# A change to a kernel

A Trainium2 kernel in raw Bass. Each change is traced through the code before it is run; then its result is given, and at the end why.

## The inputs

From the reference program:

~~~python
kernel_name = 'mk_vit_tower_cls_d2_tok_img512_r4_559c61'
~~~

The reference program's inputs, by name, type and shape:

~~~text
x: float32 [8, 32, 32, 29]
cls_tok: float32 [1, 1, 128]
L0_tok_W: float32 [29, 128]
L0_attn_Wq: float32 [128, 512]
L0_attn_Wk: float32 [128, 512]
L0_attn_Wv: float32 [128, 1024]
L0_attn_Wo: float32 [1024, 128]
L0_attn_bo: float32 [128]
L0_attn_gamma: float32 [128]
L0_attn_beta: float32 [128]
L0_ffn_W_q: float32 [128, 1024]
L0_ffn_keys: float32 [8, 64, 2, 64]
L0_ffn_down_embed: float32 [16384, 128]
L0_ffn_up_embed: float32 [16384, 128]
L1_attn_kernel: float32 [3, 128, 128]
L1_ffn_r_w1: float32 [128, 32]
L1_ffn_r_b1: float32 [32]
L1_ffn_r_w2: float32 [32, 3]
L1_ffn_r_b2: float32 [3]
L1_ffn_wq0: float32 [128, 128]
L1_ffn_wk0: float32 [128, 128]
L1_ffn_wv0: float32 [128, 128]
L1_ffn_wo0: float32 [128, 128]
L1_ffn_wq1: float32 [128, 128]
L1_ffn_wk1: float32 [128, 64]
L1_ffn_wv1: float32 [128, 64]
L1_ffn_wo1: float32 [128, 128]
L1_ffn_wq2: float32 [128, 128]
L1_ffn_wk2: float32 [128, 16]
L1_ffn_wv2: float32 [128, 16]
L1_ffn_wo2: float32 [128, 128]
~~~

## The kernel

This version passes the check below. Parts that the changes do not touch are left out, as marked.

~~~python
import math
from contextlib import ExitStack
import numpy as np
import concourse.bass as bass
from concourse import mybir
FP32 = mybir.dt.float32
I32 = mybir.dt.int32
FR = mybir.dt.float32r
ALU = mybir.AluOpType
ACT = mybir.ActivationFunctionType
AX = mybir.AxisListType.X
ds = bass.ds
B = 8
SEQ = 1025
F = 29
D = 128
H0, K0 = 8, 64
NE_HEADS, NKEYS, DKEY, TOPK = 8, 64, 64, 16
H1, K1 = 8, 16
KV_OPTS = (8, 4, 1)
RH = D // 4
T = 114
NT = 9
SP = T * NT
CH = 342
NC = SP // CH
LAST = SEQ - (NT - 1) * T
BANK = 512
RUN = [TOPK // (i + 1) for i in range(TOPK)]
START = [sum(RUN[:i]) for i in range(TOPK)]
NCAND = sum(RUN)
SINGLES = next(i for i in range(TOPK) if RUN[i] == 1)
REMOVED = -3.0e38
TH = NT * NE_HEADS
UNITS = H0 * NT
CHUNKS = H0 * NC
RANK0 = 2048
LN_EPS = 1e-5
POST_EPS = 1e-6
MASKED = -1.0e9
def lookahead_jobs():
    jobs = [(-1, 0, kind, 0, c) for kind in "qkv" for c in range(NC)]
    for s in range(UNITS + 9):
        head, r = s // NT, s % NT
        if s >= 8 and (s - 8) % 3 == 0 and (s - 8) // 3 < CHUNKS:
            jobs.append((s, 0, "o", (s - 8) // 3 // NC, (s - 8) // 3))
        if head + 1 < H0:
# ... lines 48 to 53 left out
JOBS = lookahead_jobs()
def jobs_at(slot, place):
    return [i for i, job in enumerate(JOBS) if job[:2] == (slot, place)]
def splits_before(i):
    return sum(job[2] != "o" for job in JOBS[:i])
def splits_through(kind, head):
    return splits_before(max(i for i, job in enumerate(JOBS) if job[2:4] == (kind, head))) + 1
def job_bank(i):
    return i % 8 if i < 3 * NC else 7
def vit_kernel(nc, x, cls_tok, W, Wq, Wk, Wv, Wo, bo, gamma, beta, W_q, keys, down, up, qkv,
               r_w1, r_b1, r_w2, r_b2, wq, wk, wv, wo, pe, out):
    ctx = ExitStack()
    with ctx:
        def sb(name, shape, dt=FP32):
            return ctx.enter_context(nc.sbuf_tensor(name, shape, dt))
        def signal(name):
            return ctx.enter_context(nc.semaphore(name))
        ps = ctx.enter_context(nc.psum_tensor("ps", [128, 8 * BANK], FP32))
        def banks(first, n, p, w):
            return ps[0:p, first * BANK:(first + n) * BANK].rearrange("p (n w) -> p n w", n=n)[:, :, 0:w]
# ... lines 74 to 108 left out
        xn = sb("xn", [T, NT, D])
# ... lines 110 to 122 left out
        WIDE = 17424
        arena_words = WIDE + 2 * NT * CH + 4
        arena = nc.lookup_mloc(sb("arena", [128, arena_words])).addr
        def place(name, word, shape, dt=FP32):
            word = (word + 7) // 8 * 8
            words = (math.prod(shape[1:]) + 7) // 8 * 8
            assert word + words <= arena_words
            return nc.alloc_sbuf_tensor_at(name, shape, dt, offset=arena + 4 * word), word + words
# ... lines 131 to 180 left out
        STAGES = ("first", "lookup", "second", "last")
# ... lines 182 to 247 left out
        QUADS = 2 * NC * NT
        LOOK_STEP = QUADS // NT
# ... lines 250 to 261 left out
        NLOAD = [0]
        block = ctx.enter_context(nc.Block())
        def end_round(eng, go):
            eng.drain().then_inc(arrived, 1)
            eng.wait_ge(go, 1)
            eng.sem_clear(go)
        @block.sync
        def _(sp):
            def load(dst, src):
                NLOAD[0] += 16
                sp.dma_start(dst, src).then_inc(loaded, 16)
# ... lines 273 to 310 left out
            def load_image(b):
                xb = xs[ds(b, 1), :, :].rearrange("b s f -> (b s) f")
                sp.dma_start(xin[1:T, 0, :], xb[0:T - 1, :]).then_inc(x_loaded, 16)
                sp.dma_start(xin[:, 1:NT - 1, :], xb[T - 1:T * (NT - 1) - 1, :]
                             .rearrange("(t p) f -> p t f", p=T)).then_inc(x_loaded, 16)
                sp.dma_start(xin[0:LAST, NT - 1, :], xb[T * (NT - 1) - 1:SEQ - 1, :]).then_inc(x_loaded, 16)
            def finish(b):
                sp.wait_ge(round_done, 1)
                ob = out[ds(b, 1), :, :].rearrange("b s d -> (b s) d")
                sp.dma_start(ob[0:T * (NT - 1), :].rearrange("(t p) d -> p t d", p=T),
                             y[:, 0:NT - 1, :]).then_inc(stored, 16)
                sp.dma_start(ob[T * (NT - 1):SEQ, :], y[0:LAST, NT - 1, :]).then_inc(stored, 16)
            def next_round():
                sp.wait_ge(arrived, 4)
                sp.sem_clear(range(in_round[0].num, in_round[-1].num + 1))
                for go in (go_pool, go_act, go_dve, go_pe):
                    sp.sem_inc(go, 1)
# ... lines 328 to 343 left out
        NL = NLOAD[0]
        @block.gpsimd
        def _(pool):
# ... lines 347 to 365 left out
            nc.gpsimd.iota(rank_i[:], pattern=[[-T, NT]], base=RANK0,
                           channel_multiplier=-1).then_inc(pool_setup, 1)
            def one_round(new, old):
                done = [0]
                def link(ins):
                    done[0] += 1
                    ins.then_inc(pool_seq, 1)
                    pool.wait_ge(pool_seq, done[0])
                if old:
# ... lines 375 to 382 left out
                    nc.gpsimd.memset(v2[:, :, :, K1:K1 + 1], 1.0).then_inc(pads_zero, 1)
                for t in range(NT + 2 if new else 0):
                    if t < NT:
                        pool.wait_ge(top_ready, t + 1)
# ... lines 387 to 420 left out
        def _(act):
            def copy(dst, src):
                return nc.scalar.activation(dst, src, ACT.Copy)
            def one_round(new, old):
                def normed_T(k):
                    act.wait_ge(xnT_ps[k], 1)
                    copy((xnT_look if k == 1 else xnT)[:].rearrange("p (c w) -> p c w", c=NC),
                         banks(0, 3, D, CH)).then_inc(xnT_ready[k], 1)
                def result_chunk(gc):
                    g, c = gc // NC, gc % NC
                    act.wait_ge(pv3_quad, (gc + 1) * NT)
                    copy(o2T[:, g, CH * c:CH * (c + 1)], ps[:, 4 * BANK:4 * BANK + CH]).then_inc(o3_sb, 1)
                def look_exp(t):
                    act.wait_ge(logit_ready, t + 1)
                    nc.scalar.activation(prob[:, t % 4, :, :], prob[:, t % 4, :, :], ACT.Exp).then_inc(cexp_done, 1)
                def look_hidden():
                    act.wait_ge(hexp_ps, 1)
                    nc.scalar.activation(hexp[:], ps[0:T, 7 * BANK:7 * BANK + NT * NCAND].rearrange(
                        "p (t c) -> p t c", t=NT), ACT.Gelu).then_inc(gelu_done, 1)
                def first_half():
# ... lines 441 to 443 left out
                    def high_part(i):
                        _, _, kind, head, c = JOBS[i]
                        act.wait_ge(job_ps, splits_before(i) + 1)
                        bank = ps[:, job_bank(i) * BANK:(job_bank(i) + 1) * BANK]
                        if kind == "v":
                            copy(v_high[:, head % 2, 3 * c:3 * c + 3, :].rearrange("p t d -> p (t d)"),
                                 bank[0:T, 0:3 * D]).then_inc(high_done, 1)
                        else:
                            dst = q_parts if kind == "q" else k_high
                            copy(dst[:, head % 2, CH * c:CH * (c + 1)], bank[:, 0:CH]).then_inc(high_done, 1)
                    for i in jobs_at(-1, 0):
                        high_part(i)
                    for s in range(UNITS + 9):
# ... lines 457 to 471 left out
                        c = (s - 7) // 3
                        if (s - 7) % 3 == 0 and 0 <= c < CHUNKS:
                            act.wait_ge(pv_done, c + 1)
                            if c >= 2:
# ... lines 476 to 480 left out
                        if 0 <= u < UNITS:
                            c, j = u // 3, u % 3
                            act.wait_ge(probT_ps, u + 1)
                            if j == 0 and c >= 2:
                                act.wait_ge(pv_done, c - 1)
                            dst = pt_high[:, c % 2, :].rearrange("p (i k q) -> p i k q", i=NC, k=3)
                            copy(dst[:, :, :, T * j:T * (j + 1)],
                                 banks(3, 3, T, CH).rearrange("p i (k q) -> p i k q", k=3)).then_inc(probT_high, 1)
                def second_half():
# ... lines 490 to 493 left out
                    for t in range(NT):
# ... lines 495 to 497 left out
                        nc.scalar.activation(mring[:, t % 2, 0:SEQ], ps[0:T, 0:SEQ], ACT.Exp,
                                             bias=rowmax[:, t:t + 1], scale=1.0,
                                             accum_out=rowsum[:, t:t + 1]).then_inc(p1_ready, 1)
                    if new:
                        normed_T(1)
                    normed_T(3)
                    act.wait_ge(route_in, 1)
                    nc.scalar.activation(small[0:1, 16:19], small[0:1, 13:16], ACT.Exp,
                                         accum_out=small[0:1, 19:20]).then_inc(route_exp, 1)
                    if new:
                        look_hidden()
                    for i in range(8):
# ... lines 510 to 515 left out
                        else:
                            nc.scalar.activation(dst, banks(3, 3, D, CH), ACT.Identity,
                                                 bias=mark[:, 2:3], scale=1.0).then_inc(q2_act, 1)
                if new:
                    first_half()
                if old:
# ... lines 522 to 525 left out
                for m in range(QUADS + LOOK_STEP):
                    if old and m < QUADS:
                        kk = LAST if m % NT == NT - 1 else T
                        for n in (2 * m, 2 * m + 1):
                            act.wait_ge(s3_ps, n + 1)
                            if n >= 4:
                                act.wait_ge(pv3_quad, n // 2 - 1)
                            nc.scalar.activation(p2[0:kk, n % 4, :, :], banks(2 * (n % 2), 2, kk, CH),
                                                 ACT.Exp).then_inc(p3_ready, 1)
                    if old and m > 0 and m % NT == 0 and m <= QUADS:
                        result_chunk(m // NT - 1)
                    if new and m > LOOK_STEP and m % LOOK_STEP == 2:
                        look_exp(m // LOOK_STEP - 1)
                if new:
                    act.wait_ge(wexpT_ps, 1)
                    copy(wexpT.rearrange("p (c w) -> p c w", c=NC), banks(3, 3, NCAND, CH)).then_inc(wexpT_sb, 1)
                end_round(act, go_act)
            one_round(True, False)
            with act.Fori(1, B) as b:
                one_round(True, True)
            one_round(False, True)
        @block.vector
        def _(dve):
            dve.wait_ge(pool_setup, 2)
            nc.vector.tensor_copy(rank[:], rank_i[:])
            nc.vector.memset(small[:, 0:1], 1.0)
            nc.vector.memset(small[:, 1:2], 0.0)
            nc.vector.reduce_max(mark[:], marks[:].rearrange("p n j c -> p n (j c)"),
                                 axis=AX).then_inc(dve_setup, 1)
            dve.wait_ge(dve_setup, 1)
            nc.vector.tensor_scalar(q_sign[:], mark[:, 0:1], -1.0, None, ALU.mult)
            nc.vector.tensor_tensor(k_sign[:], mark[:, 2:3], mark[:, 1:2], ALU.subtract).then_inc(dve_setup, 1)
            dve.wait_ge(dve_setup, 2)
            dve.wait_ge(setup_T, 1)
            nc.vector.tensor_copy(big[:, 2048:3072], ps[:, 0:1024])
            nc.vector.tensor_copy(big[:, 3072:3584], ps[:, 1024:1536])
            nc.vector.tensor_copy(w_down[:], ps[:, 1536:1536 + NCAND]).then_inc(setup_copied, 1)
            dve.wait_ge(setup_sim, 1)
            nc.vector.tensor_copy(w_sim[:], ps[:, 4 * BANK:6 * BANK]).then_inc(setup_done, 1)
            def one_round(new, old):
                done = [0]
                def link(ins):
                    done[0] += 1
                    ins.then_inc(dve_seq, 1)
                    dve.wait_ge(dve_seq, done[0])
                def stats_of(src):
                    for t in range(NT):
                        last = nc.vector.bn_stats(stats[:, t, :], src[:, t, :])
                    link(last)
                def rstd(eps):
                    for t in range(NT):
                        last = nc.vector.bn_aggr(mv[:, t, :], stats[:, t, :])
                    link(last)
                    r, a, c, v = (rst[:, i, :] for i in range(4))
                    link(nc.vector.tensor_scalar_add(v, mv[:, :, 1], eps))
                    link(nc.vector.tensor_scalar(r.bitcast(I32), v.bitcast(I32), -0.5, 1597463007.0,
                                                 ALU.mult, ALU.add))
                    for _ in range(3):
                        link(nc.vector.tensor_tensor(a, r, r, ALU.mult))
                        link(nc.vector.scalar_tensor_tensor(c, a, -0.5, v, ALU.mult, ALU.mult))
                        link(nc.vector.scalar_tensor_tensor(r, c, 1.5, r, ALU.add, ALU.mult))
                def rstd_of(src, eps):
                    stats_of(src)
                    rstd(eps)
                def normalise(dst, src):
                    for t in range(NT):
                        last = nc.vector.tensor_scalar(dst[:, t, :], src[:, t, :], mv[:, t, 0:1],
                                                       rst[:, 0, t:t + 1], ALU.subtract, ALU.mult)
                    return last
                def over_tiles(v):
                    return v[:].rearrange("p (a n) -> p a n", a=1).broadcast_to([T, NT, D])
                def wide(v):
                    return v[:].rearrange("p (c j) d -> p c (j d)", c=NC)
                def row_max(first, dst):
                    return nc.vector.tensor_reduce(dst, ps[0:T, first:first + SEQ], axis=AX, op=ALU.max, negate=True)
                def y_free():
                    dve.wait_ge(stored, 32)
                    dve.sem_clear(stored)
                def first_half():
                    dve.wait_ge(tok_ready, 1)
                    dve.wait_ge(cls_loaded, 32)
                    link(nc.vector.tensor_tensor(wide(h_new), banks(3, 3, T, 3 * D), wide(base), ALU.add))
                    rstd_of(h_new, LN_EPS)
                    normalise(xn, h_new).then_inc(xn_ready[0], 1)
                    dve.wait_ge(xn_ready[0], 1)
                    if old:
                        y_free()
                    nc.vector.tensor_tensor(y[:], xn[:], over_tiles(bo_t), ALU.add)
                    def rest(i):
                        _, _, kind, head, c = JOBS[i]
                        dve.wait_ge(high_done, splits_before(i) + 1)
                        bank = ps[:, job_bank(i) * BANK:(job_bank(i) + 1) * BANK]
                        if kind == "v":
                            src = v_high[:, head % 2, 3 * c:3 * c + 3, :].rearrange("p t d -> p (t d)")
                            dst = v_rest[:, head % 2, 3 * c:3 * c + 3, :].rearrange("p t d -> p (t d)")
                            whole = bank[0:T, 0:3 * D]
                        else:
                            part = slice(CH * c, CH * (c + 1))
                            rows = slice(K0, 2 * K0) if kind == "q" else slice(0, 2 * K0)
                            src = (q_parts if kind == "q" else k_high)[rows, head % 2, part]
                            dst = (q_parts if kind == "q" else k_rest)[rows, head % 2, part]
                            whole = bank[rows, 0:CH]
                        nc.vector.tensor_tensor(dst, whole, src.bitcast(FP32), ALU.subtract).then_inc(rest_done, 1)
                    for i in jobs_at(-1, 0):
                        rest(i)
                    for s in range(UNITS + 9):
                        for i in jobs_at(s, 0):
                            if JOBS[i][2] != "o":
                                rest(i)
                        c = (s - 8) // 3
                        if (s - 8) % 3 == 0 and 0 <= c < CHUNKS:
                            link(nc.vector.reciprocal(rrec[:, 3 * c:3 * c + 3], rowsum[:, 3 * c:3 * c + 3]))
                            dve.wait_ge(oproj_done, c + 1)
                            for j in range(3):
                                t = (3 * c + j) % NT
                                last = nc.vector.scalar_tensor_tensor(
                                    y[:, t, :], ps[0:T, 7 * BANK + j * D:7 * BANK + (j + 1) * D],
                                    rrec[:, 3 * c + j:3 * c + j + 1], y[:, t, :], ALU.mult, ALU.add)
                            last.then_inc(y_added, 1)
                        if s < UNITS:
                            dve.wait_ge(score_sb, s + 1)
                            if s >= 3:
                                dve.wait_ge(probT_ps, s - 2)
                            link(nc.vector.tensor_scalar(mring[:, s % 3, 0:SEQ], ring[:, s % 3, 0:SEQ], 0.0,
                                                         MASKED * math.sqrt(K0), ALU.is_equal, ALU.mult))
                            nc.vector.tensor_tensor_reduce(
                                out=mring[:, s % 3, 0:SEQ], in0=ring[:, s % 3, 0:SEQ], in1=mring[:, s % 3, 0:SEQ],
                                scale=-1.0 / math.sqrt(K0), scalar=3.0e38, op0=ALU.add, op1=ALU.min,
                                accum_out=rowmax[:, s:s + 1]).then_inc(masked, 1)
                        for i in jobs_at(s, 1):
                            rest(i)
                        u = s - 2
                        if 0 <= u < UNITS:
                            c, j = u // 3, u % 3
                            dve.wait_ge(probT_high, u + 1)
                            part = (slice(0, T), slice(None), slice(None), slice(T * j, T * (j + 1)))
                            high = pt_high[:, c % 2, :].bitcast(FP32).rearrange("p (i k q) -> p i k q", i=NC, k=3)
                            dst = pt_rest[:, c % 2, :].rearrange("p (i k q) -> p i k q", i=NC, k=3)
                            nc.vector.tensor_tensor(dst[part],
                                                    banks(3, 3, T, CH).rearrange("p i (k q) -> p i k q", k=3),
                                                    high[part], ALU.subtract).then_inc(probT_sb, 1)
                        if old and s == UNITS:
                            stats_of(h)
                        elif old and s == UNITS + 1:
                            rstd(LN_EPS)
                        elif old and s == UNITS + 2:
                            normalise(xn, h).then_inc(xn_ready[2], 1)
                result_parts = (
                    lambda: (dve.wait_ge(y_added, CHUNKS), stats_of(y)),
                    lambda: rstd(POST_EPS),
                    lambda: link(normalise(y, y)),
                    lambda: (link(nc.vector.tensor_tensor(y[:], y[:], over_tiles(gamma_t), ALU.mult)),
                             link(nc.vector.tensor_tensor(y[:], y[:], over_tiles(beta_t), ALU.add))),
                    lambda: link(nc.vector.tensor_tensor(h_new[:], h_new[:], y[:], ALU.add)),
                    lambda: stats_of(h_new),
                    lambda: rstd(LN_EPS),
                    lambda: normalise(xn, h_new).then_inc(xn_ready[1], 1))
                def second_half():
                    if not new:
                        rstd_of(h, LN_EPS)
                        normalise(xn, h).then_inc(xn_ready[2], 1)
                    dve.wait_ge(q1_ps, 2)
                    nc.vector.tensor_copy(k1T.rearrange("p (c w) -> p c w", c=NC), banks(3, 3, D, CH)).then_inc(q1_dve, 1)
                    dve.wait_ge(q1_dve, 1)
                    nc.vector.reduce_sum(small[:, 6:7], k1T[:, 0:SEQ], axis=AX).then_inc(ksum_ready, 1)
                    dve.wait_ge(q1_ps, 3)
                    nc.vector.tensor_copy(v1.rearrange("p (c j) d -> p c (j d)", c=NC),
                                          banks(0, 3, T, 3 * D)).then_inc(q1_dve, 1)
                    dve.wait_ge(rs_ps, 1)
                    rs, eq = small[0:T, 20:20 + NT], small[0:T, 30:30 + NT]
                    link(nc.vector.memset(rs, -3.0e38))
                    nc.vector.tensor_scalar(rs[:, 0:NT - 1], ps[0:T, 6 * BANK:6 * BANK + NT - 1], -1.0, None, ALU.mult)
                    link(nc.vector.tensor_scalar(rs[0:LAST, NT - 1:NT], ps[0:LAST, 6 * BANK + NT - 1:6 * BANK + NT],
                                                 -1.0, None, ALU.mult))
                    nc.vector.reduce_max(small[0:T, 2:3], rs, axis=AX).then_inc(rs_part, 1)
                    dve.wait_ge(rs_all, 1)
                    link(nc.vector.scalar_tensor_tensor(eq, rs, small[0:T, 4:5], rank[:], ALU.is_equal, ALU.mult))
                    nc.vector.reduce_max(small[0:T, 3:4], eq, axis=AX).then_inc(rs_part, 1)
                    dve.wait_ge(rs_all, 2)
                    link(nc.vector.tensor_tensor(small[0:T, 7:8], small[0:T, 5:6], small[0:T, 1:2], ALU.subtract))
                    link(nc.vector.scalar_tensor_tensor(small[0:T, 1:2], small[0:T, 7:8], small[0:T, 0:1],
                                                        small[0:T, 1:2], ALU.mult, ALU.add))
                    nc.vector.memset(small[0:T, 0:1], 0.0)
                    keep = small[0:T, 40:40 + NT]
                    link(nc.vector.tensor_scalar(keep, rank[:], small[0:T, 1:2], None, ALU.not_equal))
                    for s in range(NT + 2):
                        if s < NT:
                            dve.wait_ge(s1_ps, s + 1)
                            row_max(0, rowmax[:, s:s + 1]).then_inc(s1_max, 1)
                        u = s - 1
                        if 0 <= u < NT:
                            dve.wait_ge(p1T_ps, u + 1)
                            if u >= 2:
                                dve.wait_ge(o1_ps, u - 1)
                            nc.vector.tensor_copy(pt1[:, u % 2, :, :].rearrange("p (i k) q -> p i (k q)", i=NC),
                                                  banks(3, 3, T, CH)).then_inc(p1T_sb, 1)
                        u = s - 2
                        if 0 <= u < NT:
                            link(nc.vector.reciprocal(rrec[:, u:u + 1], rowsum[:, u:u + 1]))
                            link(nc.vector.tensor_tensor(rrec[:, u:u + 1], rrec[:, u:u + 1], keep[:, u:u + 1], ALU.mult))
                            dve.wait_ge(o1_ps, u + 1)
                            nc.vector.scalar_tensor_tensor(
                                h[:, u, :], ps[0:T, (6 + u % 2) * BANK:(6 + u % 2) * BANK + D], rrec[:, u:u + 1],
                                h[:, u, :], ALU.mult, ALU.add).then_inc(o1_read, 1)
                        if new and s < len(result_parts):
                            if s == len(result_parts) - 1:
                                dve.wait_ge(xnT_ps[2], 1)
                            result_parts[s]()
                    dve.wait_ge(o1_read, NT)
                    rstd_of(h, LN_EPS)
                    if new:
                        dve.wait_ge(xnT_ps[1], 1)
                    normalise(xn, h).then_inc(xn_ready[3], 1)
                    dve.wait_ge(xnT_ready[3], 1)
                    link(nc.vector.reduce_sum(small[:, 8:9], xnT[:, 0:SEQ], axis=AX))
                    nc.vector.tensor_scalar(small[:, 9:10], small[:, 8:9], 1.0 / SEQ, None, ALU.mult).then_inc(mean_ready, 1)
                    dve.wait_ge(r1_ps, 1)
                    nc.vector.tensor_scalar(small[0:RH, 10:11], ps[0:RH, 6 * BANK:6 * BANK + 1], rb1[:], 0.0,
                                            ALU.add, ALU.max).then_inc(r1_ready, 1)
                    dve.wait_ge(r2_ps, 1)
                    lg, ex, oh = small[0:1, 13:16], small[0:1, 16:19], small[0:1, 50:53]
                    link(nc.vector.tensor_tensor(lg, ps[0:1, 7 * BANK:7 * BANK + 3], rb2[:], ALU.add))
                    link(nc.vector.reduce_max(small[0:1, 12:13], lg, axis=AX))
                    nc.vector.tensor_scalar(lg, lg, small[0:1, 12:13], None, ALU.subtract).then_inc(route_in, 1)
                    dve.wait_ge(route_exp, 1)
                    link(nc.vector.reciprocal(small[0:1, 11:12], small[0:1, 19:20]))
                    link(nc.vector.tensor_scalar(lg, ex, small[0:1, 11:12], None, ALU.mult))
                    link(nc.vector.reduce_max(small[0:1, 12:13], lg, axis=AX))
                    link(nc.vector.tensor_scalar(oh, lg, small[0:1, 12:13], None, ALU.is_equal))
                    link(nc.vector.tensor_tensor(small[0:1, 54:55], oh[:, 0:1], oh[:, 1:2], ALU.mult))
                    link(nc.vector.tensor_tensor(oh[:, 1:2], oh[:, 1:2], small[0:1, 54:55], ALU.subtract))
                    link(nc.vector.tensor_tensor(small[0:1, 55:56], oh[:, 0:1], oh[:, 1:2], ALU.add))
                    nc.vector.tensor_scalar(oh[:, 2:3], small[0:1, 55:56], -1.0, 1.0, ALU.mult,
                                            ALU.add).then_inc(onehot, 1)
                    dve.wait_ge(onehot_ps, 1)
                    link(nc.vector.tensor_copy(small[:, 57:60], ps[:, 6 * BANK:6 * BANK + 3]))
                    wf = [(w_sel[:], w_all), (wo_sel[:].rearrange("p g n -> p (g n)"), wo_all)]
                    for i in range(3):
                        for dst, src in wf:
                            w = src[:, i, :] if src is w_all else src[:, i, :, :].rearrange("p g n -> p (g n)")
                            s = small[:, 57 + i:58 + i]
                            if i == 0:
                                last = nc.vector.tensor_scalar(dst, w, s, None, ALU.mult)
                            else:
                                last = nc.vector.scalar_tensor_tensor(dst, w, s, dst, ALU.mult, ALU.add)
                        link(last)
                    for n, scale in enumerate((1.0 / math.sqrt(K1), 1.0)):
                        src = w_sel[:, D * n:D * (n + 1)].rearrange("p (h a c) -> p h a c", h=H1, a=1)
                        last = nc.vector.tensor_scalar(w_thrice[:, n, :, 0:3, :], src.broadcast_to([D, H1, 3, K1]),
                                                       scale, None, ALU.mult)
                    last.then_inc(wsel_ready, 1)
                    for i in range(8):
                        dve.wait_ge(q2_act, i + 1)
                        dst = (q4 if i % 2 == 0 else k4)[:, i // 2, :].rearrange("p (c w) -> p c w", c=NC)
                        nc.vector.scalar_tensor_tensor(
                            dst, qk_high[:, i % 2, :].bitcast(FP32).rearrange("p (c w) -> p c w", c=NC),
                            (q_sign if i % 2 == 0 else k_sign)[:], banks(3 * (i % 2), 3, D, CH),
                            ALU.mult, ALU.add).then_inc(q2_dve, 1)
                    dve.wait_ge(pads_zero, 2)
                    dve.wait_ge(q2_ps, 9)
                    for c in range(NC):
                        last = nc.vector.tensor_copy(
                            v2[:, 3 * c:3 * c + 3, :, 0:K1],
                            ps[0:T, c * BANK:c * BANK + 3 * D].rearrange("p (t h c) -> p t h c", t=3, h=H1))
                    last.then_inc(q2_dve, 1)
                    for n in range(PASS1):
                        dve.wait_ge(s2_ps, n + 1)
                        row_max(4 * BANK * (n % 2), rowmax[:, n:n + 1]).then_inc(s2_max, 1)
                    dve.wait_ge(s2_max, PASS1)
                    link(nc.vector.tensor_copy(max_high[:], rowmax[:]))
                    heads = mpad[:].rearrange("p g t (j m) -> p (g t j) m", j=2)
                    nc.vector.tensor_copy(heads[:, :, 3 * K1], max_high[:].bitcast(FP32))
                    nc.vector.tensor_tensor(heads[:, :, 3 * K1 + 1], rowmax[:], max_high[:].bitcast(FP32),
                                            ALU.subtract).then_inc(m_ready, 1)
                    for g in range(4):
                        dve.wait_ge(mT_ps, g + 1)
                        nc.vector.tensor_tensor(q4[:, g, :].rearrange("p (c w) -> p c w", c=NC),
                                                banks(3 * (g % 2), 3, D, CH),
                                                q4[:, g, :].bitcast(FP32).rearrange("p (c w) -> p c w", c=NC),
                                                ALU.add).then_inc(q2_shift, 1)
                def best_of_sides(t):
                    dve.wait_ge(sim_ps, t + 1)
                    sims = ps[0:T, 6 * BANK:8 * BANK].rearrange("p (g k) -> p g k", k=NKEYS)
                    tt = top[:, t % 2, :, :, :].rearrange("p s h k -> p (s h) k")
                    for g in range(2 * NE_HEADS):
                        last = nc.vector.max(tt[:, g, 0:8], sims[:, g, :])
                    link(last)
                    for g in range(2 * NE_HEADS):
                        last = nc.vector.match_replace(simw[:, g, :], tt[:, g, 0:8], sims[:, g, :], REMOVED)
                    last.then_inc(sim_read, 1)
                    dve.wait_ge(sim_read, t + 1)
                    for g in range(2 * NE_HEADS):
                        last = nc.vector.max(tt[:, g, 8:16], simw[:, g, :])
                    last.then_inc(top_ready, 1)
                def mark_best(t):
                    dve.wait_ge(cand_ready, t + 1)
                    for half in range(2):
                        src = (cand if half == 0 else left)[:, t % 2, :, :]
                        places = slice(8 * half, 8 * half + 8)
                        for g in range(NE_HEADS):
                            last = nc.vector.max(best[:, t % 2, g, places], src[:, g, :])
                        link(last)
                        for g in range(NE_HEADS):
                            last = nc.vector.match_replace(left[:, t % 2, g, :], best[:, t % 2, g, places],
                                                           src[:, g, :], REMOVED)
                        if half == 0:
                            link(last)
                    last.then_inc(marked, 1)
                def weight_sums(t):
                    g = slice(NE_HEADS * t, NE_HEADS * (t + 1))
                    dve.wait_ge(weighed, t + 1)
                    link(nc.vector.reduce_sum(rowsum[:, g], prob[:, t % 4, :, :], axis=AX))
                    nc.vector.reciprocal(rrec[:, g], rowsum[:, g]).then_inc(wsum_ready, 1)
                def over_heads(t):
                    dve.wait_ge(wnorm_ready, t + 1)
                    return nc.vector.reduce_sum(wexp[:, t, :], prob[:, t % 4, :, :].rearrange("p h c -> p c h"),
                                                axis=AX)
                def normalise_chunk(n):
                    g, c = n // NC, n % NC
                    dve.wait_ge(sum_ps, n + 1)
                    recip = stage[:, SP:SP + CH]
                    link(nc.vector.reciprocal(recip, ps[:, 5 * BANK:5 * BANK + CH]))
                    nc.vector.tensor_tensor(o2T[:, g, CH * c:CH * (c + 1)], o2T[:, g, CH * c:CH * (c + 1)],
                                            recip, ALU.mult).then_inc(o3_norm, 1)
                if new:
                    first_half()
                else:
                    y_free()
                if old:
                    second_half()
                else:
                    for part in result_parts:
                        part()
                chunks = 0
                for t in range(NT + 3):
                    if new:
                        if t < NT:
                            best_of_sides(t)
                        if 0 <= t - 1 < NT:
                            mark_best(t - 1)
                        if 0 <= t - 2 < NT:
                            weight_sums(t - 2)
                        if t - 3 >= 0:
                            last = over_heads(t - 3)
                    while old and chunks < 2 * NC and (NT * (chunks + 1) + LOOK_STEP - 1) // LOOK_STEP <= t:
                        normalise_chunk(chunks)
                        chunks += 1
                if new:
                    link(last)
                    dve.wait_ge(gelu_done, 1)
                    nc.vector.tensor_tensor(wexp[:], wexp[:], hexp[:], ALU.mult).then_inc(wexp_ready, 1)
                if old:
                    dve.wait_ge(y2_ps, 1)
                    nc.vector.tensor_tensor(wide(y), banks(0, 3, T, 3 * D), wide(h), ALU.add).then_inc(round_done, 1)
                if new:
                    dve.wait_ge(eout_ps, 1)
                    nc.vector.tensor_tensor(wide(h), banks(0, 3, T, 3 * D), wide(h_new), ALU.add)
                end_round(dve, go_dve)
            one_round(True, False)
            with dve.Fori(1, B) as b:
                one_round(True, True)
            one_round(False, True)
        @block.tensor
        def _(pe_):
            def mm(out_, lhsT, rhs, start=True, stop=True):
                return nc.tensor.matmul(out_, lhsT, rhs, start=start, stop=stop)
            pe_.wait_ge(pool_setup, 2)
            pe_.wait_ge(loaded, NL)
            for hh in range(NE_HEADS):
                nc.tensor.transpose(ps[:, hh * 128:(hh + 1) * 128], big[:, hh * 128:(hh + 1) * 128], ident[:])
                nc.tensor.transpose(ps[:, 1024 + hh * 64:1024 + (hh + 1) * 64],
                                    stage[0:NKEYS, hh * 128:(hh + 1) * 128], ident[0:NKEYS, 0:NKEYS])
            nc.tensor.transpose(ps[:, 1536:1536 + NCAND], stage[0:NCAND, 1024:1152],
                                ident[0:NCAND, 0:NCAND]).then_inc(setup_T, 1)
            pe_.wait_ge(setup_copied, 1)
            for hh in range(NE_HEADS):
                for s in range(2):
                    r = slice(64 * s, 64 * s + 64)
                    last = mm(ps[:, (4 + s) * BANK + hh * 64:(4 + s) * BANK + (hh + 1) * 64],
                              big[r, 2048 + hh * 128:2048 + (hh + 1) * 128], big[r, 3072 + hh * 64:3072 + (hh + 1) * 64])
            last.then_inc(setup_sim, 1)
            pe_.wait_ge(setup_done, 1)
            def one_round(new, old):
                def three_chunks(first, lhsT, rhs):
                    for c in range(NC):
                        last = mm(ps[0:lhsT.shape[1], (first + c) * BANK:(first + c) * BANK + CH], lhsT,
                                  rhs[:, CH * c:CH * (c + 1)])
                    return last
                def tokens_T(src, width, first=0):
                    for t in range(NT):
                        at = (first + t // 3) * BANK + (t % 3) * T
                        last = nc.tensor.transpose(ps[0:width, at:at + T], src[:, t, :], ident[0:T, 0:T])
                    return last
                def by_token(first, xT_, rhs):
                    for t in range(NT):
                        at = (first + t // 3) * BANK + (t % 3) * D
                        last = mm(ps[0:T, at:at + D], xT_[:, T * t:T * (t + 1)], rhs)
                    return last
                def normed_T(k):
                    pe_.wait_ge(xn_ready[k], 1)
                    tokens_T(xn, D).then_inc(xnT_ps[k], 1)
                    pe_.wait_ge(xnT_ready[k], 1)
                def first_half():
                    pe_.wait_ge(x_loaded, 48)
                    pe_.sem_clear(x_loaded)
                    tokens_T(xin, F).then_inc(xT_ps, 1)
                    pe_.wait_ge(xT_ready, 1)
                    by_token(3, xinT, w_tok[:]).then_inc(tok_ready, 1)
# ... lines 934 to 959 left out
                    for s in range(UNITS + 9):
                        if s < UNITS:
                            head, t = s // NT, s % NT
                            if s >= 1:
                                pe_.wait_ge(score_sb, s)
                            if t == 0 and head:
                                pe_.wait_ge(rest_done, splits_through("k", head))
                            for n, k_part in enumerate((k_high, k_rest)):
# ... lines 968 to 974 left out
                        if 0 <= c < CHUNKS:
# ... lines 976 to 982 left out
                            for kt in range(3 * j, 3 * j + 3):
                                for n, (vp, pp) in enumerate(((v_high, pt_high), (v_high, pt_rest), (v_rest, pt_high))):
                                    last = mm(ps[:, 6 * BANK:6 * BANK + CH], vp[:, par, kt, :],
                                              pp[:, c % 2, CH * kt:CH * (kt + 1)], start=(kt == 0 and n == 0),
                                              stop=(kt == NT - 1 and n == 2))
                            if j == 2:
                                last.then_inc(pv_done, 1)
# ... lines 990 to 1001 left out
                def second_half():
# ... lines 1003 to 1010 left out
                    last.then_inc(rs_ps, 1)
                    if new:
                        pe_.wait_ge(y_added, CHUNKS)
                    pe_.wait_ge(q1_dve, 2)
                    pe_.wait_ge(rs_part, 1)
                    for s in range(NT + 2):
# ... lines 1017 to 1033 left out
                        if 0 <= u < NT:
# ... lines 1035 to 1041 left out
                            last.then_inc(o1_ps, 1)
                    if new:
                        normed_T(1)
                    normed_T(3)
# ... lines 1046 to 1050 left out
                    mm(ps[:, 6 * BANK:6 * BANK + 3], ones1[:], small[0:1, 50:53]).then_inc(onehot_ps, 1)
                    if new:
                        look_hidden()
                    pe_.wait_ge(wsel_ready, 1)
# ... lines 1055 to 1082 left out
                def values(m):
                    gc, kt = m // NT, m % NT
                    kk = LAST if kt == NT - 1 else T
                    pe_.wait_ge(p3_ready, 2 * m + 2)
                    if kt == 0 and gc >= 1:
                        pe_.wait_ge(o3_sb, gc)
                    for j in range(4):
                        last = mm(ps[32 * j:32 * j + 32, 4 * BANK:4 * BANK + CH],
                                  v2[0:kk, kt, 4 * (gc // NC) + j, :], p2[0:kk, 2 * (m % 2) + j // 2, j % 2, :],
                                  start=(kt == 0), stop=(kt == NT - 1))
                    last.then_inc(pv3_quad, 1)
                def sums(gc):
                    g, c = gc // NC, gc % NC
                    pe_.wait_ge(o3_sb, gc + 1)
                    if gc >= 1:
                        pe_.wait_ge(o3_norm, gc)
                    mm(ps[:, 5 * BANK:5 * BANK + CH], sum_row[:], o2T[:, g, CH * c:CH * (c + 1)]).then_inc(sum_ps, 1)
                def look_hidden():
                    for t in range(NT):
                        at = 7 * BANK + t * NCAND
                        last = mm(ps[0:T, at:at + NCAND], xnT_look[:, T * t:T * (t + 1)], w_down[:])
                    last.then_inc(hexp_ps, 1)
                def similarities(t):
                    if t >= 1:
                        pe_.wait_ge(sim_read, t)
                    else:
                        pe_.wait_ge(gelu_done, 1)
                    for n in range(2):
                        at = (6 + n) * BANK
                        last = mm(ps[0:T, at:at + BANK], xnT_look[:, T * t:T * (t + 1)],
                                  w_sim[:, n * BANK:(n + 1) * BANK])
                    last.then_inc(sim_ps, 1)
                if new:
                    first_half()
                if old:
# ... lines 1118 to 1122 left out
                for m in range(QUADS + 1):
                    if new and m % LOOK_STEP == 0 and m < QUADS:
                        similarities(m // LOOK_STEP)
                    if old and m < QUADS:
                        gc, kt = m // NT, m % NT
                        c = gc % NC
                        kk = LAST if kt == NT - 1 else T
                        for n in (2 * m, 2 * m + 1):
# ... lines 1131 to 1138 left out
                            last.then_inc(s3_ps, 1)
                    if old and m >= 1:
                        values(m - 1)
                    if old and m > NT and (m - 1) % NT == 1:
                        sums((m - 1) // NT - 1)
                if old:
# ... lines 1145 to 1151 left out
                    last.then_inc(y2_ps, 1)
                if new:
                    pe_.wait_ge(wexp_ready, 1)
                    tokens_T(wexp, NCAND, 3).then_inc(wexpT_ps, 1)
# ... lines 1156 to 1164 left out
_INS = ['x', 'cls_tok', 'L0_tok_W', 'L0_attn_Wq', 'L0_attn_Wk', 'L0_attn_Wv', 'L0_attn_Wo', 'L0_attn_bo',
# ... lines 1166 to 1169 left out
def position_table():
    position = np.arange(2 * (SEQ - 1), dtype=np.float32)[:, None]
    div_term = np.exp(np.arange(0, D, 2, dtype=np.float32) * (-math.log(10000.0) / D))
    pe = np.zeros((2 * (SEQ - 1), D), dtype=np.float32)
    pe[:, 0::2] = np.sin(position * div_term)
    pe[:, 1::2] = np.cos(position * div_term)
    table = np.zeros((SP, D), np.float32)
    table[1:SEQ] = pe[:SEQ - 1]
    return table
def kernel(**inputs):
# ... lines 1180 to 1183 left out
    for name in _INS + ['position_table']:
        a = position_table() if name == 'position_table' else np.ascontiguousarray(inputs[name])
        arrays[f"in_{name}"] = a
        aps[name] = nc.dram_tensor(f"in_{name}", a.shape, mybir.dt.from_np(a.dtype), kind="ExternalInput").ap()
    out = nc.dram_tensor("out", (B, SEQ, D), FP32, kind="ExternalOutput").ap()
# ... lines 1189 to 1195 left out
~~~

## The check

Each version is built for the chip and then run in the instruction-level simulator with its race detector on. The run must end, and the outputs must be finite and agree with the reference within bounds. A version can fail by a data race, a semaphore race, a deadlock, NaN or inf, wrong values, a read of memory that it has not written, or a refusal by the build. The simulator fills memory that was never written with NaN and refuses most reads of bytes that still belong to an earlier tile.

## Change 1, to the kernel above

~~~diff
--- before.py
+++ after.py
@@ -727,10 +727,10 @@
                             nc.vector.scalar_tensor_tensor(
                                 h[:, u, :], ps[0:T, (6 + u % 2) * BANK:(6 + u % 2) * BANK + D], rrec[:, u:u + 1],
                                 h[:, u, :], ALU.mult, ALU.add).then_inc(o1_read, 1)
-                        if new and s < len(result_parts):
-                            if s == len(result_parts) - 1:
+                        if new and 0 <= u < len(result_parts):
+                            if u == len(result_parts) - 1:
                                 dve.wait_ge(xnT_ps[2], 1)
-                            result_parts[s]()
+                            result_parts[u]()
                     dve.wait_ge(o1_read, NT)
                     rstd_of(h, LN_EPS)
                     if new:
~~~

### Trace

1. The diff has one hunk, in the `for s in range(NT + 2)` loop of the vector engine's `second_half`. The guard, the test for the last part, and the index of `result_parts` go from `s` to `u`. The parts touch `y`, `h_new`, `xn`, `stats`, `mv`, `rst`, and the semaphores `y_added`, `xnT_ps[2]`, `xn_ready[1]`, `dve_seq`. No PSUM bank, shape or operand changes.

2. Which `u` reaches the new line? The body sets `u = s - 1`, then `u = s - 2`, and nothing reassigns it. With NT = 9, s runs 0 to 10. At s=0 and s=1, u is -2 and -1, so nothing is called and no negative index arises. At s=2 part 0 runs; at s=5 part 3; at s=9 part 7. At s=10, u=8 fails `u < 8`. All eight parts still run once, in order, two trips later.

3. Could the delayed part 7 close a cycle? The tensor engine runs `normed_T(1)` after its own loop, waiting on `xn_ready[1]`. Before part 7 at s=9, the vector engine waits for `p1T_ps` 9, `o1_ps` 7 and `o1_ps` 8. All are raised inside the tensor engine's loop, ahead of `normed_T(1)`. Some of that loop is left out, but the s=9 vector work up to `o1_read` keeps its old place, and part 7 adds nothing in front of it. The last `o1_ps` (9) is waited for at s=10, likewise produced in the loop. Scalar's `normed_T(1)` also follows its loop over t.

4. What if tensor needs something held up by the earlier parts? Its loop is preceded by `pe_.wait_ge(y_added, CHUNKS)`. Vector raises that in `first_half`, with CHUNKS = 8*3 = 24, before `second_half` begins. Part 0's own `y_added` wait is therefore met by earlier vector work, not by anything later. Part 7's `xnT_ps[2]` concerns the transpose of old `h`; its inputs were raised at slot UNITS+2 of `first_half`, and part 7 waited for it before too.

5. Does moving part 0 behind the first `rrec` write expose `rrec`? Formerly part 0's wait for `y_added` preceded the s=2 `reciprocal(rrec[:, 0:1], ...)`; now it follows. The final `first_half` readers of `rrec` are the `scalar_tensor_tensor` updates of `y`. Vector has since passed linked operations such as `link(nc.vector.memset(rs, -3.0e38))`, and the tensor engine started its loop only after y_added reached 24, so vector's `s1_ps` wait at s=0 already implies those reads completed. Ordering holds by semaphore.

6. Are the scratch buffers shared inside the loop? The attention work uses `rowmax`, `pt1`, `rowsum`, `rrec`, `keep` and `h`; parts use `stats`, `mv`, `rst`, `y`, `h_new` and finally `xn`. Within the printed vector loop no name overlaps. The older users of `mv` and `rst`, the `normalise(xn, h)` for `xn_ready[2]`, come before part 1 still.

7. After the loop, `rstd_of(h, LN_EPS)` overwrites `stats`, `mv` and `rst`, while part 7's `normalise` is only signalled, not linked. The gap shrank from three trips to one. At s=10 two `link` calls follow it, the first waiting for a later vector operation; the skill's PSUM page calls VectorE's queue strict FIFO. Then `wait_ge(o1_read, NT)` and `link(last)` in `stats_of` come before `bn_aggr` writes `mv`. The gap is smaller but not gone.

8. Read-after-write of the parts: `stats_of`, `rstd`, `normalise(y, y)`, gamma, beta and the `h_new` add each end in `link`, so every next part sees landed data. The Trainium skill's vector page says DRAIN alone does not make such reads safe; here the link is inside the part, not dependent on trip spacing.

9. `xn` lifetime: part 7 writes at s=9 after `xnT_ps[2]`; the next writer, `normalise(xn, h)`, still waits `xnT_ps[1]`. `xn_ready[1]` gets one increment per round as before. In rounds with `old` false the plain `for part in result_parts` is untouched; with `new` false the guard skips. `y` is stored only after `round_done`, later than all parts. Placements in the arena are left out and carry no weight.

10. No fault was found. The riskiest new access is the `mv`/`rst` rewrite after the later part 7, closed by the s=10 links and `link(last)` in `stats_of`. The forecast is a pass.

Verdict before the run: it passes the check (chance of passing: 95 in 100).

### Result

The version passed the check.

## Why change 1 passed

A near version failed with a data race:

~~~text
RaceCondition: Single-core race (core 0)
WRITE(xn) without proper synchronization with prior op READ(xn) which is PE instruction #4204, but this WRITE is only synchronized with PE instructions through #4194.
Prior Instruction I-12677 :  PE Matmult wait:S[xn_ready_lookup]>=1 out=[dt.float32@ps_set:[[4096, 128], [1, 114]]] in=[dt.float32@ident_set:[[128, 114], [1, 114]], dt.float32@xn_set:[[1152, 114], [1, 128]]] start_tensor_calc=True stop_tensor_calc=True is_transpose=True tile_size=(128, 128) tile_position=(0, 0) 
[cut]
~~~

From that version to this one:

~~~diff
--- before.py
+++ after.py
@@ -728,5 +728,5 @@
                                 h[:, u, :], ps[0:T, (6 + u % 2) * BANK:(6 + u % 2) * BANK + D], rrec[:, u:u + 1],
                                 h[:, u, :], ALU.mult, ALU.add).then_inc(o1_read, 1)
-                        if new and u < len(result_parts):
+                        if new and 0 <= u < len(result_parts):
                             if u == len(result_parts) - 1:
                                 dve.wait_ge(xnT_ps[2], 1)
~~~

It could most easily have broken at the guard `if new and 0 <= u < len(result_parts):`. In this loop `u` ends as `s - 2`, so it is -2 and -1 in the first two trips, and Python accepts negative indices. With `0 <=`, the eight parts run once each, at s=2 to s=9, and part 7 alone carries the wait `dve.wait_ge(xnT_ps[2], 1)`.

The near version tested only `u < len(result_parts)`. At s=0 it ran `result_parts[-2]`, an `rstd`. At s=1 it ran `result_parts[-1]`, which writes `xn` and raises `xn_ready[1]` without the wait, since -1 is not 7.

The tensor engine's later `normed_T(1)` could then pass its wait on that early increment and transpose `xn` while the proper part 7 at s=9 had still to write it. The message fits: the prior read is a transpose of `xn` waiting on `S[xn_ready_lookup]>=1`, and the write is ordered only through an earlier PE instruction. That the write is the s=9 one is likely; the cut message does not name it. The rule comes from the code: `xn_ready[1]` must not be raised before the write of `xn` that `normed_T(1)` is to read.

On a chip. No chip run of this version is shown, and a pass in the simulator leaves that open.

The trace in hindsight. The forecast was right. Step 2 decided it: `u` is -2 and -1 at s=0 and s=1, the guard skips both, and parts 0 to 7 run at s=2 to s=9. Recounted: CHUNKS is 24; the s=9 waits are `p1T_ps` 9, `o1_ps` 7 and 8; part 7 moved from three trips before the loop's end to one.

Step 10 named the `mv`/`rst` rewrite as the riskiest access; the near run shows that the guard of step 2 carried the risk. Steps 3 and 5 rest partly on left-out lines of the tensor engine's loop. The pass settles, for the simulator, the doubts about a cycle and about `rrec`.

To carry over. When a list of deferred steps is re-indexed by a lagged loop variable, check the first trips for negative indices: Python then runs the last entries early, with their semaphore increments and without a wait keyed to the positive last index.
